# A change to a kernel

A Trainium2 kernel in raw Bass. Each change is traced through the code before it is run; then its result is given, and at the end why.

## The inputs

From the reference program:

~~~python
kernel_name = 'mk_xattn_ffn_d1_seqx_r8_15c625'
~~~

The reference program's inputs, by name, type and shape:

~~~text
x: float32 [64, 128, 128]
ctx_1024: float32 [64, 120, 128]
mask_BxS2_bf0: bool [64, 120]
L0_xattn_wq: float32 [128, 128]
L0_xattn_bq: float32 [128]
L0_xattn_wk: float32 [128, 128]
L0_xattn_bk: float32 [128]
L0_xattn_wv: float32 [128, 128]
L0_xattn_bv: float32 [128]
L0_xattn_wo: float32 [128, 128]
L0_xattn_bo: float32 [128]
L0_ffn_gate_w: float32 [128, 8]
L0_ffn_bias: float32 [8]
L0_ffn_up_w: float32 [8, 128, 512]
L0_ffn_up_b: float32 [8, 512]
L0_ffn_down_w: float32 [8, 512, 128]
L0_ffn_down_b: float32 [8, 128]
L0_ffn_sw_up: float32 [128, 512]
L0_ffn_sb_up: float32 [512]
L0_ffn_sw_down: float32 [512, 128]
L0_ffn_sb_down: float32 [128]
~~~

## The kernel

This version passes the check below. Parts that the changes do not touch are left out, as marked.

~~~python
from contextlib import ExitStack
import numpy as np
import concourse.bass as bass
from concourse import mybir
F32 = mybir.dt.float32
F32R = mybir.dt.float32r
BF16 = mybir.dt.bfloat16
U8 = mybir.dt.uint8
I32 = mybir.dt.int32
ALU = mybir.AluOpType
ACT = mybir.ActivationFunctionType
AX = mybir.AxisListType
NB, LQ, LK, D = 64, 128, 120, 128
NE, FF = 8, 512
GB = 4
NG = NB // GB
T = GB * LQ
TK = GB * LK
BIG = float(2.0 ** 100)
EPS = 1e-5
SCALE = float(1.0 / np.sqrt(8.0))
TOK = NB * LQ
NT = 2 * TOK // T + NE - 1
REGION = TOK + T
XROWS = NE * REGION + (NE - 1) * T
RW = 140
R_W, R_F, R_ID, R_PAD = 128, 136, 137, 138
WW = 2064
W_UPL, W_DNH, W_DNL, W_UPB, W_DNB, W_F, W_OH = 512, 1024, 1536, 2048, 2052, 2053, 2056
TAIL_SLOT = 4.2
PORTIONS = ((0, 2), (2, 4), (4, 6), (6, 8), (8, 10), (10, 12), (12, 14), (14, 15), (15, 16))
NPOR = len(PORTIONS)
PORTION_OF = [p for p, (a, z) in enumerate(PORTIONS) for _ in range(a, z)]
PB = 4 * max(z - a for a, z in PORTIONS)
NRB = 4
EARLY = 6
TILES = ([("shared", n) for n in range(EARLY)] + [("routed", r) for r in range(NT)]
         + [("shared", n) for n in range(EARLY, NG)])
R0 = EARLY
LATE0 = EARLY + NT
FIN0 = LATE0 + 3
NX, NP, RG, NWT, NXT, NWS, NYO, NF = 5, 8, 5, 4, 3, 4, 3, 5
C_ID, C_TRIL, C_PRIO, C_MJ, C_SEL, C_EPS = 0, 128, 256, 264, 268, 272
C_BASE, C_TAU, C_EO, C_REG, C_TOK, C_PAD, C_N = 274, 282, 322, 331, 340, 404, 408
KB = LK // 4
HW = 9
HEAD_AT = (0, 23, 46, 96)
RANK, SCAN = 18, 5
# ... lines 49 to 64 left out
def mask_constants():
    c = np.zeros((4, 32, 4, 128), np.float32)
    key = KB * np.arange(4)[None, :, None] + np.arange(KB)[:, None, None]
    c[:, 0:KB] = np.where(key > np.arange(128), -BIG, 0.0)
    c[:, KB] = 1.0
    one = np.zeros((4, 32, 32), np.float32)
    one[:, 0:KB, 0:KB] = np.eye(KB)
    return c.reshape(128, 512), one.reshape(128, 32)
def stage_order():
    plan = []
    def at(slot, stage, n, i=0):
        time = 7.0 * slot if slot <= 64 else 448 + TAIL_SLOT * (slot - 64)
        plan.append((time, len(plan), stage, n, i))
# ... lines 78 to 124 left out
    for after, stage in ((.1, "x1st"), (.1, "ln2"), (2.0, "rs2"), (3.0, "nb2"), (3.2, "xh2"), (5.0, "x2T"), (6.0, "x2Ts"), (7.0, "router")):
# ... lines 126 to 147 left out
        for (stage, i), after in zip((("er", 0), ("route", 0), ("route", 1), ("route", 2), ("rank", 0), ("place", 0)), steps):
# ... lines 149 to 151 left out
    t0, step = end - 0.5, 1.6
    for ti, (kind, n) in enumerate(TILES):
        def on(k, stage, i=0, ti=ti):
            plan.append((t0 + step * (4 * ti + k), len(plan), stage, ti, i))
# ... lines 156 to 168 left out
        on(8.7, "yT")
        if kind == "routed":
            on(8.8, "yo")
            on(8.9, "send")
        elif ti < FIN0:
            on(8.8, "yo")
    waiting = [n for kind, n in TILES[:FIN0] if kind == "shared"]
    late, f, done = list(range(FIN0, len(TILES))), 0, []
    while waiting or late:
        time = t0 + step * 4 * LATE0 + 27.0 + 4.0 * f
        if late and (not waiting or t0 + step * (4 * late[0] + 8.8) <= time):
            key = ("finT", late.pop(0))
        elif waiting:
            key = ("finE", waiting.pop(0))
        if key[0] == "finT":
            time = max(time, t0 + step * (4 * key[1] + 8.8))
        done.append(time)
        load = done[f - NF + 1] + .45 if f >= NF - 1 else t0 + step * (4 * LATE0 + 9) + .01 * f
        plan.append((load, len(plan), "f_load", f, 0))
        plan.append((time - 1.5, len(plan), "fsum", f, 0))
        plan.append((time, len(plan), *key, 0))
        plan.append((time + .5, len(plan), "out", f, 0))
        f += 1
    return [(s, n, i) for _, _, s, n, i in sorted(plan)]
EMPTIES = {"xT": ("xTs", 1), "k": ("k", 1), "q": ("q", 1), "V": ("V", 1), "A": ("max", 4), "nmT": ("nmTs", 1),
           "B": ("exp", 4), "PV": ("us", 1), "tz": ("norm", 1), "tO": ("oTs", 1), "wo": ("x1", 1), "x2T": ("x2Ts", 1), "router": ("router", 1),
           "rank": ("place", 1), "up": ("gelu", 1), "down": ("ye", 1), "t_xT": ("t_xs", 1), "yT": ("yo", 1), "bo": ("bo", 1), "vis": ("vis", 1)}
def bank_table(order):
    scores, others, table = [(i, None) for i in range(5)], [(i, None) for i in range(5, 8)], {}
    freed_by = {v: k for k, (v, _) in EMPTIES.items()}
    freed_by["finT"] = "yT"
    tiles = False
    def pool(stage):
        return scores if tiles or stage in ("A", "B") else others
    for stage, n, i in [("vis", 0, 0), ("bo", 0, 0)] + order:
        if stage == "up" and not tiles:
            tiles = True
            scores += others
        if stage in EMPTIES and not (stage == "down" and i):
            table[stage, n, i] = [pool(stage).pop(0) for _ in range(EMPTIES[stage][1])]
        if stage in freed_by:
            by_half = stage in ("max", "exp")
            had = (freed_by[stage], n, i // 2 if by_half else i)
            for g, (b, _) in enumerate(table.get(had, [])):
                if not by_half or g // 2 == i % 2:
                    pool(had[0]).append((b, had + (g,)))
    return table
def xattn_moe_kernel(nc, x, ctxT, mask, maskT, wqT, wkT, wvT, woT, bqT, bkT, bvT, bo, gate_w, gbias,
                     up_w, down_w, wtail, sw_up, sb_upT, sw_down, sb_downT, consts, causal, unit, out):
    m_dram = nc.dram_tensor("m_scratch", (NB, LK), BF16, kind="Internal").ap()
    x1_dram = nc.dram_tensor("x1_scratch", (TOK, D), F32, kind="Internal").ap()
    xs_dram = nc.dram_tensor("xs_scratch", (XROWS, RW), F32, kind="Internal").ap()
    y_dram = nc.dram_tensor("y_scratch", (2 * TOK + NT * T, D), F32, kind="Internal").ap()
    w_dram = nc.dram_tensor("w_scratch", (NE * 128, WW), F32, kind="Internal").ap()
    order = stage_order()
    bank_of = bank_table(order)
    fins = [(s, n) for s, n, _ in order if s in ("finT", "finE")]
    fin_of = {key: f for f, key in enumerate(fins)}
    def fin_group(f):
        stage, ti = fins[f]
        return TILES[ti][1] if stage == "finT" else ti
    with ExitStack() as ctx:
        def sb(name, shape, dt=F32):
            return ctx.enter_context(nc.sbuf_tensor(name, shape, dt))
        def sem(name):
            return ctx.enter_context(nc.semaphore(name))
        def f(ap):
            return ap.bitcast(F32)
        banks = [ctx.enter_context(nc.psum_tensor(f"bank{i}", [128, 512], F32)) for i in range(8)]
        con = sb("con", [128, C_N])
        ident = con[:, C_ID:C_ID + 128]
# ... lines 240 to 250 left out
        vis = sb("vis", [128, NB], BF16)
# ... lines 252 to 287 left out
        x2t = sb("x2t", [128, NG, T])
# ... lines 289 to 318 left out
        shb = sb("shb", [128, 8])
# ... lines 320 to 322 left out
        ws_ = [sb(f"ws{i}", [128, 4]) for i in range(NWS)]
        ti_ = [sb(f"ti{i}", [128, 4], I32) for i in range(NWS)]
        second = sb("second", [128, 4])
        place = sb("place", [128, 4])
        am = sb("am", [128, 4])
        ar = sb("ar", [128, 4])
        tiny = sb("tiny", [128, 4])
        gf_ = [sb(f"gf{i}", [128, T]) for i in range(2)]
        ye_ = [sb(f"ye{i}", [128, T]) for i in range(2)]
        xh_ = [sb(f"xh{i}", [128, T], F32R) for i in range(2)]
        xl_ = [sb(f"xl{i}", [128, T], F32R) for i in range(2)]
        gh_ = [sb(f"gh{i}", [128, T], F32R) for i in range(RG)]
        gl_ = [sb(f"gl{i}", [128, T], F32R) for i in range(3)]
        with ExitStack() as attention:
            def asb(name, shape, dt=F32):
                return attention.enter_context(nc.sbuf_tensor(name, shape, dt))
# ... lines 339 to 345 left out
        def room(name, floats, used):
            if floats > used:
                sb(name, [128, floats - used])
        xt_ = [sb(f"xt{i}", [128, 4, RW]) for i in range(NXT)]
        wt_ = [sb("wt0", [128, WW], F32R)]
        fx_ = [sb(f"fx{i}", [128, GB, 128]) for i in range(2)]
        room("room_k", 2 * 16 * (LK + LQ), NXT * 4 * RW + WW + 2 * T)
        yo_ = [sb(f"yo{i}", [128, 4, 128]) for i in range(NYO)]
        fa_ = [sb(f"fa{i}", [128, GB, 128]) for i in range(NF)]
        room("room_v", 2 * 16 * 128, (NYO + NF) * T)
        fx_ += [sb(f"fx{i}", [128, GB, 128]) for i in range(2, NF)]
        fb_ = [sb(f"fb{i}", [128, GB, 128]) for i in range(NF)]
# ... lines 358 to 368 left out
        d_x1 = [sem(f"d_x1_{i}") for i in range(NX)]
# ... lines 370 to 372 left out
        d_y = [sem(f"d_y{i}") for i in range(NYO)]
        d_sc = [sem(f"d_sc{i}") for i in range(NRB)]
        d_t = [sem(f"d_t{i}") for i in range(NXT)]
        d_wt = [sem(f"d_wt{i}") for i in range(NWT)]
        d_f = [sem(f"d_f{i}") for i in range(NF)]
        d_out = [sem(f"d_out{i}") for i in range(NF)]
        p_set, p_tiny, p_vz, p_kb, p_qb, p_rs1, p_rs2, p_xb, p_cut, p_wl, p_lo, p_fs = map(
            sem, ("p_set", "p_tiny", "p_vz", "p_kb", "p_qb", "p_rs1", "p_rs2", "p_xb", "p_cut", "p_wl", "p_lo", "p_fs"))
# ... lines 381 to 386 left out
        v_xl, v_id2, v_wm, v_ws, v_lo, v_ye, v_yo, v_fa, v_fin = map(
            sem, ("v_xl", "v_id2", "v_wm", "v_ws", "v_lo", "v_ye", "v_yo", "v_fa", "v_fin"))
        a_xh1, a_xT, a_K, a_Q, a_V, a_ex, a_U, a_oc, a_oT, a_xh2, a_x2T, a_er, a_wh, a_xh, a_ge, a_hi = map(
            sem, ("a_xh1", "a_xT", "a_K", "a_Q", "a_V", "a_ex", "a_U", "a_oc", "a_oT", "a_xh2", "a_x2T", "a_er", "a_wh", "a_xh", "a_ge", "a_hi"))
        m_vis, m_bo, m_xT, m_K, m_Q, m_V, m_A, m_nT, m_B, m_PV, m_tz, m_tO, m_wo, m_x2T, m_rt, m_rk = map(
            sem, ("m_vis", "m_bo", "m_xT", "m_K", "m_Q", "m_V", "m_A", "m_nT", "m_B", "m_PV", "m_tz", "m_tO", "m_wo", "m_x2T", "m_rt", "m_rk"))
        m_tx, m_up, m_dn, m_yT = map(sem, ("m_tx", "m_up", "m_dn", "m_yT"))
        def scattered(p):
            return 16 * sum(2 * GB * (z - a) for q, (a, z) in enumerate(PORTIONS) if q < p and q % NRB == p % NRB)
        block = ctx.enter_context(nc.Block())
        @block.sync
        def _(e):
            def load_x(n):
                e.dma_start(x_[n % NX][:, :, :], x[GB * n:GB * n + GB].rearrange("b q d -> q b d")).then_inc(d_x[n % NX], 16)
            def load_m(n):
                for g in range(4):
                    e.dma_start(mrow_[n % 2][32 * g + KB:32 * g + KB + 1, :, :, :],
                                m_dram[GB * n:GB * n + GB].rearrange("b (c k) -> b c k", c=4).unsqueeze(0)).then_inc(d_m[n % 2], 16)
            def load_ctx(n):
                e.dma_start(cx_[n % 2][:, :], ctxT[:, TK * n:TK * n + TK]).then_inc(d_cx[n % 2], 16)
# ... lines 407 to 432 left out
            for stage, n, i in order:
# ... lines 434 to 480 left out
                elif stage == "t_load":
# ... lines 482 to 492 left out
                    row = e.value_load(tab[0:1, r:r + 1], min_val=0, max_val=XROWS - T)
                    e.dma_start(xt_[r % NXT][:, :, :], xs_dram[bass.ds(row, T)].rearrange("(p c) w -> p c w", c=4)).then_inc(d_t[r % NXT], 16)
                elif stage == "t_loadw":
                    r = TILES[n][1]
                    if r == 0:
                        e.wait_ge(d_wst, 16 * NE)
                        e.wait_ge(d_wtl, 16)
                        e.wait_ge(a_xh2, GB * NG)
                        for q in range(NX):
                            e.wait_ge(d_x1[q], 16 * ((NG - 1 - q) // NX + 1))
                    if r >= NWT:
                        e.wait_ge(v_ye, n - NWT + 1)
                    row = e.value_load(tab[0:1, NT + r:NT + r + 1], min_val=0, max_val=128 * (NE - 1))
                    e.dma_start(f(wt_[r % NWT][:, :]), w_dram[bass.ds(row, 128)]).then_inc(d_wt[r % NWT], 16)
                elif stage == "f_load":
                    ff, g = n, fin_group(n)
                    if ff == 0:
                        for q in range(NYO):
                            e.wait_ge(d_y[q], 64 * ((NT - 1 - q) // NYO + 1))
                        for r in range(NX):
                            e.wait_ge(d_x1[r], 16 * ((NG - 1 - r) // NX + 1))
                    if ff >= NF:
                        e.wait_ge(d_out[ff % NF], 16 * (ff // NF))
                        e.wait_ge(v_fin, 5 * (ff - NF + 1))
                    for c, dst in enumerate((fa_, fb_)):
                        e.dma_start(dst[ff % NF][:, :, :], y_dram[TOK * c + T * g:TOK * c + T * g + T]
                                    .rearrange("(b q) d -> q b d", b=GB)).then_inc(d_f[ff % NF], 16)
                    e.dma_start(fx_[ff % NF][:, :, :], x1_dram[T * g:T * g + T].rearrange("(b q) d -> q b d", b=GB)).then_inc(d_f[ff % NF], 16)
                elif stage == "out":
                    ff, g = n, fin_group(n)
                    e.wait_ge(v_fin, 5 * (ff + 1))
                    e.dma_start(out[GB * g:GB * g + GB].rearrange("b q d -> q b d"), fx_[ff % NF][:, :, :]).then_inc(d_out[ff % NF], 16)
            for r in range(NF):
                e.wait_ge(d_out[r], 16 * ((NG - 1 - r) // NF + 1))
        @block.scalar
        def _(e):
            e.wait_ge(d_con, 16)
            e.wait_ge(d_small, 160)
            for stage, n, i in order:
# ... lines 532 to 616 left out
                elif stage == "t_xs":
# ... lines 618 to 620 left out
                    if kind == "routed":
                        e.wait_ge(m_tx, r + 1)
                        src = banks[bank_of["t_xT", n, 0][0][0]][:, :]
                    else:
# ... lines 625 to 627 left out
                elif stage == "gelu":
                    e.wait_ge(m_up, k + 1)
                    if k == 0:
                        e.wait_ge(d_sh, 32)
                    if k >= 2:
                        if k - 2 >= 4 * FIN0:
                            e.wait_ge(p_lo, k - 2 - 4 * FIN0 + 1)
                        else:
                            e.wait_ge(v_lo, k - 1)
                    kind, r = TILES[n]
                    bias = f(wt_[r % NWT][:, W_UPB + i:W_UPB + i + 1]) if kind == "routed" else shb[:, i:i + 1]
                    e.activation(gf_[k % 2][:, :], banks[bank_of["up", n, i][0][0]][:, :], ACT.Gelu, bias=bias).then_inc(a_ge, 1)
                elif stage == "hi":
                    e.wait_ge(a_ge, k + 1)
                    if k >= RG:
                        e.wait_ge(m_dn, k - RG + 1)
                    e.activation(gh_[k % RG][:, :], gf_[k % 2][:, :], ACT.Copy).then_inc(a_hi, 1)
        @block.vector
        def _(e):
            def layer_norm_stats(n, src, stats, agg, var, s_st, s_ag, s_ve, s_rs, s_nb):
                e.wait_ge(s_nb, n)
                for b in range(GB):
                    e.bn_stats(stats[:, b, :], src[:, b, :]).then_inc(s_st, 1)
                e.wait_ge(s_st, 4 * (n + 1))
                for b in range(GB):
                    e.bn_aggr(agg[:, b, :], stats[:, b, :]).then_inc(s_ag, 1)
                e.wait_ge(s_ag, 4 * (n + 1))
                e.wait_ge(s_rs, n)
                e.tensor_scalar(var[:, :], agg[:, :, 1], EPS, None, ALU.add).then_inc(s_ve, 1)
# ... lines 657 to 687 left out
            for stage, n, i in order:
# ... lines 689 to 749 left out
                elif stage == "route":
                    a, z = GB * PORTIONS[n][0], GB * PORTIONS[n][1]
                    N = z - a
                    r0 = RANK * n
                    def bc(v):
                        return v[:, 0:N].unsqueeze(2).to_broadcast([128, N, NE])
                    prio = con[:, C_PRIO:C_PRIO + 8].unsqueeze(1).to_broadcast([128, N, NE])
                    S1, S2, EQ, M = s1[:, 0:N, :], s2[:, 0:N, :], eq[:, 0:N, :], Mb[:, 0:N, :]
                    def first_of(at, src, m, pm, hot):
                        e.wait_ge(v_top, r0 + at)
                        e.tensor_reduce(m[:, 0:N], src, AX.X, ALU.max).then_inc(v_top, 1)
                        e.wait_ge(v_top, r0 + at + 1)
                        e.tensor_tensor(EQ, src, bc(m), ALU.is_equal).then_inc(v_top, 1)
                        e.wait_ge(v_top, r0 + at + 2)
                        e.tensor_tensor(EQ, EQ, prio, ALU.mult).then_inc(v_top, 1)
                        e.wait_ge(v_top, r0 + at + 3)
                        e.tensor_reduce(pm[:, 0:N], EQ, AX.X, ALU.max).then_inc(v_top, 1)
                        e.wait_ge(v_top, r0 + at + 4)
                        e.tensor_tensor(oh[:, hot, 0:N, :], EQ, bc(pm), ALU.is_equal).then_inc(v_top, 1)
# ... lines 769 to 799 left out
                elif stage == "place":
                    a, z = GB * PORTIONS[n][0], GB * PORTIONS[n][1]
                    N = z - a
# ... lines 803 to 869 left out
                elif stage == "t_w":
                    r = TILES[n][1]
                    e.wait_ge(d_t[r % NXT], 16 * (r // NXT + 1))
                    e.wait_ge(d_wt[r % NWT], 16 * (r // NWT + 1))
                    e.wait_ge(v_ws, r)
                    e.tensor_tensor(wtmp[:, :, :], xt_[r % NXT][:, :, R_W:R_W + 8],
                                    f(wt_[r % NWT][:, W_OH:W_OH + 8]).unsqueeze(1).to_broadcast([128, 4, NE]), ALU.mult).then_inc(v_wm, 1)
                    e.tensor_scalar(second[:, :], xt_[r % NXT][:, :, R_F], f(wt_[r % NWT][:, W_F:W_F + 1]), float(TOK),
                                    ALU.not_equal, ALU.mult).then_inc(v_wm, 1)
                    e.scalar_tensor_tensor(out=place[:, :], in0=xt_[r % NXT][:, :, R_PAD], scalar=float(T * r), in1=xt_[r % NXT][:, :, R_ID],
                                           op0=ALU.mult, op1=ALU.add).then_inc(v_wm, 1)
                    e.wait_ge(v_wm, 3 * (r + 1))
                    if r >= NWS:
                        e.wait_ge(v_yo, R0 + r - NWS + 1)
                        e.wait_ge(d_y[(r - NWS) % NYO], 64 * ((r - NWS) // NYO + 1))
                    e.tensor_tensor(ti_[r % NWS][:, :], place[:, :], second[:, :], ALU.add).then_inc(v_id2, 1)
                    e.tensor_reduce(ws_[r % NWS][:, :], wtmp[:, :, :], AX.X, ALU.add).then_inc(v_ws, 1)
                elif stage == "lo" and n < FIN0:
                    e.wait_ge(a_hi, k + 1)
                    if k == 3:
                        e.wait_ge(m_B, 4 * NB)
                    if k >= RG:
                        e.wait_ge(m_dn, k - RG + 1)
                    e.tensor_tensor(gl_[k % RG][:, :], gf_[k % 2][:, :], f(gh_[k % RG][:, :]), ALU.subtract).then_inc(v_lo, 1)
                elif stage == "ye":
                    kind, r = TILES[n]
                    bk = banks[bank_of["down", n, 0][0][0]]
                    e.wait_ge(m_dn, 4 * (n + 1))
                    if n > 1:
                        e.wait_ge(m_yT, n - 1)
                    if kind == "routed":
                        e.tensor_scalar(ye_[n % 2][:, :], bk[:, :], f(wt_[r % NWT][:, W_DNB:W_DNB + 1]), None, ALU.add).then_inc(v_ye, 1)
                    else:
                        e.tensor_scalar(ye_[n % 2][:, :], bk[:, :], shb[:, 4:5], 0.1, ALU.add, ALU.mult).then_inc(v_ye, 1)
                elif stage == "yo":
                    kind, r = TILES[n]
                    bk = banks[bank_of["yT", n, 0][0][0]][:, :].rearrange("p (c h) -> p c h", c=4)
                    e.wait_ge(m_yT, n + 1)
                    if kind == "routed":
                        if r == 0:
                            e.wait_ge(m_PV, NB)
                        if r >= NYO:
                            e.wait_ge(d_y[r % NYO], 64 * (r // NYO))
                        e.wait_ge(v_ws, r + 1)
                        e.tensor_tensor(yo_[r % NYO][:, :, :], bk, ws_[r % NWS][:, :].unsqueeze(2).to_broadcast([128, 4, 128]), ALU.mult).then_inc(v_yo, 1)
                    else:
                        e.tensor_copy(x2t[:, r, :].rearrange("p (c h) -> p c h", c=4), bk).then_inc(v_yo, 1)
                elif stage in ("finT", "finE"):
                    ff = fin_of[stage, n]
                    fa, fx = fa_[ff % NF], fx_[ff % NF]
                    e.wait_ge(p_fs, ff + 1)
                    e.wait_ge(d_f[ff % NF], 48 * (ff // NF + 1))
                    if stage == "finT":
                        e.wait_ge(m_yT, n + 1)
                        own = banks[bank_of["yT", n, 0][0][0]][:, :].rearrange("p (c h) -> p c h", c=4)
                    else:
                        own = x2t[:, fin_group(ff), :].rearrange("p (c h) -> p c h", c=4)
                    e.tensor_tensor(fa[:, :, :], own, fa[:, :, :], ALU.add).then_inc(v_fa, 1)
                    e.wait_ge(v_fa, ff + 1)
                    e.wait_ge(v_fin, 5 * ff)
                    e.tensor_reduce(am[:, :], fa[:, :, :], AX.X, ALU.max, apply_absolute_value=True).then_inc(v_fin, 1)
                    e.wait_ge(v_fin, 5 * ff + 1)
                    e.wait_ge(p_tiny, 1)
                    e.tensor_tensor(am[:, :], am[:, :], tiny[:, :], ALU.add).then_inc(v_fin, 1)
                    e.wait_ge(v_fin, 5 * ff + 2)
                    e.reciprocal(ar[:, :], am[:, :]).then_inc(v_fin, 1)
                    e.wait_ge(v_fin, 5 * ff + 3)
                    e.tensor_tensor(fa[:, :, :], fa[:, :, :], ar[:, :].unsqueeze(2).to_broadcast([128, GB, 128]), ALU.mult).then_inc(v_fin, 1)
                    e.wait_ge(v_fin, 5 * ff + 4)
                    e.tensor_tensor(fx[:, :, :], fa[:, :, :], fx[:, :, :], ALU.add).then_inc(v_fin, 1)
        @block.gpsimd
        def _(e):
            e.memset(onesb[:, :], 1.0).then_inc(p_set, 1)
            e.memset(nhalf[:, :], -0.5).then_inc(p_set, 1)
            e.memset(tiny[:, :], 1e-6).then_inc(p_tiny, 1)
            e.memset(padc[:, :, :], 0.0).then_inc(p_set, 1)
            e.wait_ge(p_set, 3)
            e.memset(padc[:, :, R_F:R_F + 1], -1.0).then_inc(p_set, 1)
            e.memset(padc[:, :, R_PAD:R_PAD + 1], 1.0).then_inc(p_set, 1)
            e.memset(cA[:, 0:4], 0.0).then_inc(p_set, 1)
            e.memset(cB[:, 0:4], 0.0).then_inc(p_set, 1)
            e.memset(cum[:, 0:1], 0.0).then_inc(p_set, 1)
            e.memset(cum[:, NE + 1:NE + 2], 1e6).then_inc(p_set, 1)
            for i in range(2):
                e.memset(kblk_[i][:, :, :, :], 0.0).then_inc(p_kb, 1)
            for i in range(2):
                e.memset(vm_[i][:, :, :, :], 0.0).then_inc(p_vz, 1)
                e.wait_ge(p_vz, 2 * i + 1)
                e.memset(vm_[i][:, :, :, :].rearrange("p b g (j s) -> p (b g j) s", s=32)[:, :, 8:9], 1.0).then_inc(p_vz, 1)
# ... lines 959 to 962 left out
            for stage, n, i in order:
# ... lines 964 to 993 left out
                elif stage == "scatter":
# ... lines 995 to 1002 left out
                    for c in range(2):
                        e.indirect_dma_start(xs_dram, bass.IndirectOffsetOnAxis(ap=idx[:, c, i:i + 1], axis=0), rows[:, i, :],
                                             None).then_inc(d_sc[n % NRB], 16)
                elif stage == "send":
                    r = TILES[n][1]
                    e.wait_ge(v_yo, n + 1)
                    e.wait_ge(v_id2, r + 1)
                    for c in range(4):
                        e.indirect_dma_start(y_dram, bass.IndirectOffsetOnAxis(ap=ti_[r % NWS][:, c:c + 1], axis=0),
                                             yo_[r % NYO][:, c, :], None).then_inc(d_y[r % NYO], 16)
                elif stage == "fsum":
                    ff = n
                    e.wait_ge(d_f[ff % NF], 48 * (ff // NF + 1))
                    e.tensor_tensor(fa_[ff % NF][:, :, :], fa_[ff % NF][:, :, :], fb_[ff % NF][:, :, :], ALU.add).then_inc(p_fs, 1)
                elif stage == "lo" and n >= FIN0:
                    e.wait_ge(a_hi, k + 1)
                    if k >= RG:
                        e.wait_ge(m_dn, k - RG + 1)
                    e.tensor_tensor(gl_[k % RG][:, :], gf_[k % 2][:, :], f(gh_[k % RG][:, :]), ALU.subtract).then_inc(p_lo, 1)
        @block.tensor
        def _(e):
            def emptied(had):
                if had is None:
                    return
                stage, n, i, g = had
                t = GB * n + i
                if stage == "vis":
                    e.wait_ge(v_poi, 2)
                elif stage == "bo":
                    e.wait_ge(v_bob, 1)
                elif stage == "xT":
                    e.wait_ge(a_xT, n + 1)
                elif stage == "k":
                    e.wait_ge(a_K, n + 1)
                elif stage == "q":
                    e.wait_ge(a_Q, n + 1)
                elif stage == "V":
                    e.wait_ge(a_V, n + 1)
                elif stage == "A":
                    e.wait_ge(v_mx, 4 * t + g + 1)
                elif stage == "nmT":
                    e.wait_ge(v_nT, n + 1)
                elif stage == "B":
                    e.wait_ge(a_ex, 4 * t + g + 1)
                elif stage == "PV":
                    e.wait_ge(a_U, t + 1)
                elif stage == "tz":
                    e.wait_ge(v_on, t + 1)
                elif stage == "tO":
                    e.wait_ge(a_oT, t + 1)
                elif stage == "wo":
                    e.wait_ge(v_x1, t + 1)
                elif stage == "x2T":
                    e.wait_ge(a_x2T, n + 1)
                elif stage == "router":
                    e.wait_ge(v_z, n + 1)
                elif stage == "rank":
                    e.wait_ge(v_pos, SCAN * n + 2)
                elif stage == "up":
                    e.wait_ge(a_ge, 4 * n + i + 1)
                elif stage == "down":
                    e.wait_ge(v_ye, n + 1)
                elif stage == "t_xT":
                    e.wait_ge(v_xl, n + 1)
                elif stage == "yT" and n < FIN0:
                    e.wait_ge(v_yo, n + 1)
                elif stage == "yT":
                    e.wait_ge(v_fa, fin_of["finT", n] + 1)
            def take(stage, n, i):
                (b, had), = bank_of[stage, n, i]
                emptied(had)
                return banks[b]
            bk = take("vis", 0, 0)
            e.wait_ge(v_vis, 1)
            e.wait_ge(v_id, 1)
            e.wait_ge(p_set, 1)
            e.matmul(bk[:, 0:64], trilb[0:LK, :], vis[0:LK, :], start=True, stop=True)
            e.matmul(bk[:, 64:128], onesb[0:LK, :], vis[0:LK, :], start=True, stop=True, skip_group_check=True).then_inc(m_vis, 1)
            bk = take("bo", 0, 0)
            e.wait_ge(d_small, 160)
            e.matmul(bk[:, 0:128], bv[:, 0:1].to_broadcast([128, 128]), wo[:, :], start=True, stop=True).then_inc(m_bo, 1)
            e.wait_ge(d_con, 16)
            for stage, n, i in order:
# ... lines 1086 to 1187 left out
                elif stage == "rank":
                    bk = take(stage, n, i)
                    N = GB * (PORTIONS[n][1] - PORTIONS[n][0])
                    M = Mb[:, 0:N, :].rearrange("p b e -> p (b e)")
# ... lines 1192 to 1204 left out
                elif stage == "up":
# ... lines 1206 to 1212 left out
                    if k == 0:
                        e.wait_ge(p_wl, 2 * (NE + 1))
                    xh, xl = xh_[n % 2][:, :], xl_[n % 2][:, :]
                    e.matmul(bk[:, :], w[:, 128 * i:128 * i + 128], xh, start=True, stop=False)
                    e.matmul(bk[:, :], w[:, 128 * i:128 * i + 128], xl, start=False, stop=False)
                    e.matmul(bk[:, :], w[:, W_UPL + 128 * i:W_UPL + 128 * i + 128], xh, start=False, stop=True).then_inc(m_up, 1)
                elif stage == "down":
                    kind, r = TILES[n]
                    bk = take(stage, n, i) if i == 0 else bk_down
                    bk_down = bk
                    w = wt_[r % NWT] if kind == "routed" else wsh
                    e.wait_ge(a_hi, k + 1)
                    if n >= FIN0:
                        e.wait_ge(p_lo, k + 1 - 4 * FIN0)
                    else:
                        e.wait_ge(v_lo, k + 1)
                    h, l = gh_[k % RG][:, :], gl_[k % RG][:, :]
                    e.matmul(bk[:, :], w[:, W_DNH + 128 * i:W_DNH + 128 * i + 128], h, start=(i == 0), stop=False)
                    e.matmul(bk[:, :], w[:, W_DNL + 128 * i:W_DNL + 128 * i + 128], h, start=False, stop=False)
                    e.matmul(bk[:, :], w[:, W_DNH + 128 * i:W_DNH + 128 * i + 128], l, start=False, stop=(i == 3)).then_inc(m_dn, 1)
                elif stage == "yT":
                    bk = take(stage, n, i)
                    e.wait_ge(v_ye, n + 1)
                    for c in range(4):
                        ins = e.transpose(bk[:, 128 * c:128 * c + 128], ye_[n % 2][:, 128 * c:128 * c + 128], ident)
                    ins.then_inc(m_yT, 1)
def kernel(**inputs):
    import concourse.bacc as bacc
    from concourse.bass_utils import run_bass_kernel_spmd
    def a(name):
        return np.asarray(inputs[name])
    def c(v):
        return np.ascontiguousarray(v)
    mask = c(a("mask_BxS2_bf0")).view(np.uint8)
    wtail = np.zeros((NE, 128, WW - W_UPB), np.float32)
    wtail[:, :, 0:4] = a("L0_ffn_up_b").reshape(NE, 4, 128).transpose(0, 2, 1)
    wtail[:, :, 4] = a("L0_ffn_down_b")
    wtail[:, :, W_F - W_UPB] = 8.0 - np.arange(NE)[:, None]
    wtail[:, :, W_OH - W_UPB:W_OH - W_UPB + NE] = np.eye(NE)[:, None, :]
    by_head = np.arange(128).reshape(4, 4, 8).transpose(0, 2, 1).reshape(128)
    arrays = {
        "x": c(a("x")),
        "ctxT": c(a("ctx_1024").transpose(2, 0, 1).reshape(D, NB * LK)),
        "mask": mask.view(np.int32),
        "maskT": c(mask.T).view(np.int32),
        "wqT": c(a("L0_xattn_wq").T[:, by_head]),
        "wkT": c(a("L0_xattn_wk").T[:, by_head]),
        "wvT": c(a("L0_xattn_wv").T),
        "woT": c(a("L0_xattn_wo").T),
        "bqT": c(a("L0_xattn_bq")[by_head].reshape(128, 1)),
        "bkT": c(a("L0_xattn_bk")[by_head].reshape(128, 1)),
        "bvT": c(a("L0_xattn_bv").reshape(128, 1)),
        "bo": c(a("L0_xattn_bo")),
        "gate_w": c(a("L0_ffn_gate_w")),
        "gbias": c(a("L0_ffn_bias")),
        "up_w": c(a("L0_ffn_up_w")),
        "down_w": c(a("L0_ffn_down_w").reshape(NE, 4, 128, D).transpose(0, 2, 1, 3).reshape(NE, 128, FF)),
        "wtail": wtail.reshape(NE * 128, WW - W_UPB),
        "sw_up": c(a("L0_ffn_sw_up")),
        "sb_upT": c(a("L0_ffn_sb_up").reshape(4, 128).T),
        "sw_down": c(a("L0_ffn_sw_down").reshape(4, 128, D).transpose(1, 0, 2).reshape(128, FF)),
        "sb_downT": c(a("L0_ffn_sb_down").reshape(128, 1)),
        "consts": constants(),
        "causal": mask_constants()[0],
        "unit": mask_constants()[1],
    }
    nc = bacc.Bacc("TRN2", target_bir_lowering=False, num_devices=1)
    feeds, args = {}, []
    for name, v in arrays.items():
        feeds[f"in_{name}"] = v
        args.append(nc.dram_tensor(f"in_{name}", v.shape, mybir.dt.from_np(v.dtype), kind="ExternalInput").ap())
    args.append(nc.dram_tensor("out_0", (NB, LQ, D), F32, kind="ExternalOutput").ap())
    xattn_moe_kernel(nc, *args)
    r = run_bass_kernel_spmd(nc, [feeds], core_ids=[0])
    return r.results[0]["out_0"]
~~~

## The check

Each version is built for the chip and then run in the instruction-level simulator with its race detector on. The run must end, and the outputs must be finite and agree with the reference within bounds. A version can fail by a data race, a semaphore race, a deadlock, NaN or inf, wrong values, a read of memory that it has not written, or a refusal by the build. The simulator fills memory that was never written with NaN and refuses most reads of bytes that still belong to an earlier tile.

## Change 1, to the kernel above

~~~diff
--- before.py
+++ after.py
@@ -38,7 +38,8 @@
          + [("shared", n) for n in range(EARLY, NG)])
 R0 = EARLY
 LATE0 = EARLY + NT
-FIN0 = LATE0 + 3
+FINS = [ti for ti, (kind, _) in enumerate(TILES) if kind == "shared"]
+FIN_FROM, FIN_STEP, FIN_STEP_LAST = 20.0, 3.6, 2.6
 NX, NP, RG, NWT, NXT, NWS, NYO, NF = 5, 8, 5, 4, 3, 4, 3, 5
 C_ID, C_TRIL, C_PRIO, C_MJ, C_SEL, C_EPS = 0, 128, 256, 264, 268, 272
 C_BASE, C_TAU, C_EO, C_REG, C_TOK, C_PAD, C_N = 274, 282, 322, 331, 340, 404, 408
@@ -166,37 +167,28 @@
             on(c + 1.4, "lo", c)
             on(c + 4.1, "down", c)
         on(7.6, "ye")
-        on(8.7, "yT")
         if kind == "routed":
+            on(8.7, "yT")
             on(8.8, "yo")
             on(8.9, "send")
-        elif ti < FIN0:
-            on(8.8, "yo")
-    waiting = [n for kind, n in TILES[:FIN0] if kind == "shared"]
-    late, f, done = list(range(FIN0, len(TILES))), 0, []
-    while waiting or late:
-        time = t0 + step * 4 * LATE0 + 27.0 + 4.0 * f
-        if late and (not waiting or t0 + step * (4 * late[0] + 8.8) <= time):
-            key = ("finT", late.pop(0))
-        elif waiting:
-            key = ("finE", waiting.pop(0))
-        if key[0] == "finT":
-            time = max(time, t0 + step * (4 * key[1] + 8.8))
+    done, last = [], t0 + step * 4 * len(TILES)
+    for f, ti in enumerate(FINS):
+        time = done[-1] + (FIN_STEP if done[-1] < last else FIN_STEP_LAST) if f else t0 + step * 4 * LATE0 + FIN_FROM
+        time = max(time, t0 + step * (4 * ti + 9.0))
         done.append(time)
-        load = done[f - NF + 1] + .45 if f >= NF - 1 else t0 + step * (4 * LATE0 + 9) + .01 * f
+        load = done[f - NF] + .45 if f >= NF else t0 + step * (4 * LATE0 + 9) + .01 * f
+        plan.append((load if f >= NF else load - 20, len(plan), "f_x", f, 0))
         plan.append((load, len(plan), "f_load", f, 0))
-        plan.append((time - 1.5, len(plan), "fsum", f, 0))
-        plan.append((time, len(plan), *key, 0))
+        plan.append((time - .4, len(plan), "sum", f, 0))
+        plan.append((time, len(plan), "fin", f, 0))
         plan.append((time + .5, len(plan), "out", f, 0))
-        f += 1
     return [(s, n, i) for _, _, s, n, i in sorted(plan)]
 EMPTIES = {"xT": ("xTs", 1), "k": ("k", 1), "q": ("q", 1), "V": ("V", 1), "A": ("max", 4), "nmT": ("nmTs", 1),
            "B": ("exp", 4), "PV": ("us", 1), "tz": ("norm", 1), "tO": ("oTs", 1), "wo": ("x1", 1), "x2T": ("x2Ts", 1), "router": ("router", 1),
-           "rank": ("place", 1), "up": ("gelu", 1), "down": ("ye", 1), "t_xT": ("t_xs", 1), "yT": ("yo", 1), "bo": ("bo", 1), "vis": ("vis", 1)}
+           "rank": ("place", 1), "up": ("gelu", 1), "down": ("ye", 1), "t_xT": ("t_xs", 1), "yT": ("yo", 1), "sum": ("fin", 1), "bo": ("bo", 1), "vis": ("vis", 1)}
 def bank_table(order):
     scores, others, table = [(i, None) for i in range(5)], [(i, None) for i in range(5, 8)], {}
     freed_by = {v: k for k, (v, _) in EMPTIES.items()}
-    freed_by["finT"] = "yT"
     tiles = False
     def pool(stage):
         return scores if tiles or stage in ("A", "B") else others
@@ -222,11 +214,8 @@
     w_dram = nc.dram_tensor("w_scratch", (NE * 128, WW), F32, kind="Internal").ap()
     order = stage_order()
     bank_of = bank_table(order)
-    fins = [(s, n) for s, n, _ in order if s in ("finT", "finE")]
-    fin_of = {key: f for f, key in enumerate(fins)}
     def fin_group(f):
-        stage, ti = fins[f]
-        return TILES[ti][1] if stage == "finT" else ti
+        return TILES[FINS[f]][1]
     with ExitStack() as ctx:
         def sb(name, shape, dt=F32):
             return ctx.enter_context(nc.sbuf_tensor(name, shape, dt))
@@ -326,7 +315,6 @@
         place = sb("place", [128, 4])
         am = sb("am", [128, 4])
         ar = sb("ar", [128, 4])
-        tiny = sb("tiny", [128, 4])
         gf_ = [sb(f"gf{i}", [128, T]) for i in range(2)]
         ye_ = [sb(f"ye{i}", [128, T]) for i in range(2)]
         xh_ = [sb(f"xh{i}", [128, T], F32R) for i in range(2)]
@@ -376,21 +364,21 @@
         d_wt = [sem(f"d_wt{i}") for i in range(NWT)]
         d_f = [sem(f"d_f{i}") for i in range(NF)]
         d_out = [sem(f"d_out{i}") for i in range(NF)]
-        p_set, p_tiny, p_vz, p_kb, p_qb, p_rs1, p_rs2, p_xb, p_cut, p_wl, p_lo, p_fs = map(
-            sem, ("p_set", "p_tiny", "p_vz", "p_kb", "p_qb", "p_rs1", "p_rs2", "p_xb", "p_cut", "p_wl", "p_lo", "p_fs"))
+        p_set, p_vz, p_kb, p_qb, p_rs1, p_rs2, p_xb, p_cut, p_wl = map(
+            sem, ("p_set", "p_vz", "p_kb", "p_qb", "p_rs1", "p_rs2", "p_xb", "p_cut", "p_wl"))
         v_set, v_id, v_bob, v_km, v_vis, v_poi = map(sem, ("v_set", "v_id", "v_bob", "v_km", "v_vis", "v_poi"))
         v_st1, v_ag1, v_ve1, v_nb1, v_st2, v_ag2, v_ve2, v_nb2 = map(
             sem, ("v_st1", "v_ag1", "v_ve1", "v_nb1", "v_st2", "v_ag2", "v_ve2", "v_nb2"))
         v_mx, v_nh, v_nm, v_nT, v_rc, v_on, v_x1, v_z = map(
             sem, ("v_mx", "v_nh", "v_nm", "v_nT", "v_rc", "v_on", "v_x1", "v_z"))
         v_top, v_pos, v_idx, v_pad, v_bar, v_tab = map(sem, ("v_top", "v_pos", "v_idx", "v_pad", "v_bar", "v_tab"))
-        v_xl, v_id2, v_wm, v_ws, v_lo, v_ye, v_yo, v_fa, v_fin = map(
-            sem, ("v_xl", "v_id2", "v_wm", "v_ws", "v_lo", "v_ye", "v_yo", "v_fa", "v_fin"))
+        v_xl, v_id2, v_wm, v_ws, v_lo, v_ye, v_yo, v_fin = map(
+            sem, ("v_xl", "v_id2", "v_wm", "v_ws", "v_lo", "v_ye", "v_yo", "v_fin"))
         a_xh1, a_xT, a_K, a_Q, a_V, a_ex, a_U, a_oc, a_oT, a_xh2, a_x2T, a_er, a_wh, a_xh, a_ge, a_hi = map(
             sem, ("a_xh1", "a_xT", "a_K", "a_Q", "a_V", "a_ex", "a_U", "a_oc", "a_oT", "a_xh2", "a_x2T", "a_er", "a_wh", "a_xh", "a_ge", "a_hi"))
         m_vis, m_bo, m_xT, m_K, m_Q, m_V, m_A, m_nT, m_B, m_PV, m_tz, m_tO, m_wo, m_x2T, m_rt, m_rk = map(
             sem, ("m_vis", "m_bo", "m_xT", "m_K", "m_Q", "m_V", "m_A", "m_nT", "m_B", "m_PV", "m_tz", "m_tO", "m_wo", "m_x2T", "m_rt", "m_rk"))
-        m_tx, m_up, m_dn, m_yT = map(sem, ("m_tx", "m_up", "m_dn", "m_yT"))
+        m_tx, m_up, m_dn, m_yT, m_fs = map(sem, ("m_tx", "m_up", "m_dn", "m_yT", "m_fs"))
         def scattered(p):
             return 16 * sum(2 * GB * (z - a) for q, (a, z) in enumerate(PORTIONS) if q < p and q % NRB == p % NRB)
         block = ctx.enter_context(nc.Block())
@@ -504,23 +492,28 @@
                         e.wait_ge(v_ye, n - NWT + 1)
                     row = e.value_load(tab[0:1, NT + r:NT + r + 1], min_val=0, max_val=128 * (NE - 1))
                     e.dma_start(f(wt_[r % NWT][:, :]), w_dram[bass.ds(row, 128)]).then_inc(d_wt[r % NWT], 16)
+                elif stage == "f_x":
+                    ff, g = n, fin_group(n)
+                    if ff == 0:
+                        e.wait_ge(d_t[(NT - 1) % NXT], 16 * ((NT - 1) // NXT + 1))
+                        for r in range(NX):
+                            e.wait_ge(d_x1[r], 16 * ((NG - 1 - r) // NX + 1))
+                    if ff >= NF:
+                        e.wait_ge(d_out[ff % NF], 16 * (ff // NF))
+                    e.dma_start(fx_[ff % NF][:, :, :], x1_dram[T * g:T * g + T].rearrange("(b q) d -> q b d", b=GB)).then_inc(d_f[ff % NF], 16)
                 elif stage == "f_load":
                     ff, g = n, fin_group(n)
                     if ff == 0:
                         for q in range(NYO):
                             e.wait_ge(d_y[q], 64 * ((NT - 1 - q) // NYO + 1))
-                        for r in range(NX):
-                            e.wait_ge(d_x1[r], 16 * ((NG - 1 - r) // NX + 1))
                     if ff >= NF:
-                        e.wait_ge(d_out[ff % NF], 16 * (ff // NF))
-                        e.wait_ge(v_fin, 5 * (ff - NF + 1))
+                        e.wait_ge(m_fs, ff - NF + 1)
                     for c, dst in enumerate((fa_, fb_)):
                         e.dma_start(dst[ff % NF][:, :, :], y_dram[TOK * c + T * g:TOK * c + T * g + T]
                                     .rearrange("(b q) d -> q b d", b=GB)).then_inc(d_f[ff % NF], 16)
-                    e.dma_start(fx_[ff % NF][:, :, :], x1_dram[T * g:T * g + T].rearrange("(b q) d -> q b d", b=GB)).then_inc(d_f[ff % NF], 16)
                 elif stage == "out":
                     ff, g = n, fin_group(n)
-                    e.wait_ge(v_fin, 5 * (ff + 1))
+                    e.wait_ge(v_fin, 7 * (ff + 1))
                     e.dma_start(out[GB * g:GB * g + GB].rearrange("b q d -> q b d"), fx_[ff % NF][:, :, :]).then_inc(d_out[ff % NF], 16)
             for r in range(NF):
                 e.wait_ge(d_out[r], 16 * ((NG - 1 - r) // NF + 1))
@@ -630,10 +623,7 @@
                     if k == 0:
                         e.wait_ge(d_sh, 32)
                     if k >= 2:
-                        if k - 2 >= 4 * FIN0:
-                            e.wait_ge(p_lo, k - 2 - 4 * FIN0 + 1)
-                        else:
-                            e.wait_ge(v_lo, k - 1)
+                        e.wait_ge(v_lo, k - 1)
                     kind, r = TILES[n]
                     bias = f(wt_[r % NWT][:, W_UPB + i:W_UPB + i + 1]) if kind == "routed" else shb[:, i:i + 1]
                     e.activation(gf_[k % 2][:, :], banks[bank_of["up", n, i][0][0]][:, :], ACT.Gelu, bias=bias).then_inc(a_ge, 1)
@@ -880,11 +870,11 @@
                                            op0=ALU.mult, op1=ALU.add).then_inc(v_wm, 1)
                     e.wait_ge(v_wm, 3 * (r + 1))
                     if r >= NWS:
-                        e.wait_ge(v_yo, R0 + r - NWS + 1)
+                        e.wait_ge(v_yo, r - NWS + 1)
                         e.wait_ge(d_y[(r - NWS) % NYO], 64 * ((r - NWS) // NYO + 1))
                     e.tensor_tensor(ti_[r % NWS][:, :], place[:, :], second[:, :], ALU.add).then_inc(v_id2, 1)
                     e.tensor_reduce(ws_[r % NWS][:, :], wtmp[:, :, :], AX.X, ALU.add).then_inc(v_ws, 1)
-                elif stage == "lo" and n < FIN0:
+                elif stage == "lo":
                     e.wait_ge(a_hi, k + 1)
                     if k == 3:
                         e.wait_ge(m_B, 4 * NB)
@@ -895,53 +885,41 @@
                     kind, r = TILES[n]
                     bk = banks[bank_of["down", n, 0][0][0]]
                     e.wait_ge(m_dn, 4 * (n + 1))
-                    if n > 1:
-                        e.wait_ge(m_yT, n - 1)
                     if kind == "routed":
-                        e.tensor_scalar(ye_[n % 2][:, :], bk[:, :], f(wt_[r % NWT][:, W_DNB:W_DNB + 1]), None, ALU.add).then_inc(v_ye, 1)
+                        if r > 1:
+                            e.wait_ge(m_yT, r - 1)
+                        e.tensor_scalar(ye_[r % 2][:, :], bk[:, :], f(wt_[r % NWT][:, W_DNB:W_DNB + 1]), None, ALU.add).then_inc(v_ye, 1)
                     else:
-                        e.tensor_scalar(ye_[n % 2][:, :], bk[:, :], shb[:, 4:5], 0.1, ALU.add, ALU.mult).then_inc(v_ye, 1)
+                        e.tensor_scalar(x2t[:, r, :], bk[:, :], shb[:, 4:5], 0.1, ALU.add, ALU.mult).then_inc(v_ye, 1)
                 elif stage == "yo":
-                    kind, r = TILES[n]
+                    r = TILES[n][1]
                     bk = banks[bank_of["yT", n, 0][0][0]][:, :].rearrange("p (c h) -> p c h", c=4)
-                    e.wait_ge(m_yT, n + 1)
-                    if kind == "routed":
-                        if r == 0:
-                            e.wait_ge(m_PV, NB)
-                        if r >= NYO:
-                            e.wait_ge(d_y[r % NYO], 64 * (r // NYO))
-                        e.wait_ge(v_ws, r + 1)
-                        e.tensor_tensor(yo_[r % NYO][:, :, :], bk, ws_[r % NWS][:, :].unsqueeze(2).to_broadcast([128, 4, 128]), ALU.mult).then_inc(v_yo, 1)
-                    else:
-                        e.tensor_copy(x2t[:, r, :].rearrange("p (c h) -> p c h", c=4), bk).then_inc(v_yo, 1)
-                elif stage in ("finT", "finE"):
-                    ff = fin_of[stage, n]
-                    fa, fx = fa_[ff % NF], fx_[ff % NF]
-                    e.wait_ge(p_fs, ff + 1)
-                    e.wait_ge(d_f[ff % NF], 48 * (ff // NF + 1))
-                    if stage == "finT":
-                        e.wait_ge(m_yT, n + 1)
-                        own = banks[bank_of["yT", n, 0][0][0]][:, :].rearrange("p (c h) -> p c h", c=4)
-                    else:
-                        own = x2t[:, fin_group(ff), :].rearrange("p (c h) -> p c h", c=4)
-                    e.tensor_tensor(fa[:, :, :], own, fa[:, :, :], ALU.add).then_inc(v_fa, 1)
-                    e.wait_ge(v_fa, ff + 1)
-                    e.wait_ge(v_fin, 5 * ff)
-                    e.tensor_reduce(am[:, :], fa[:, :, :], AX.X, ALU.max, apply_absolute_value=True).then_inc(v_fin, 1)
-                    e.wait_ge(v_fin, 5 * ff + 1)
-                    e.wait_ge(p_tiny, 1)
-                    e.tensor_tensor(am[:, :], am[:, :], tiny[:, :], ALU.add).then_inc(v_fin, 1)
-                    e.wait_ge(v_fin, 5 * ff + 2)
+                    e.wait_ge(m_yT, r + 1)
+                    if r == 0:
+                        e.wait_ge(m_PV, NB)
+                    if r >= NYO:
+                        e.wait_ge(d_y[r % NYO], 64 * (r // NYO))
+                    e.wait_ge(v_ws, r + 1)
+                    e.tensor_tensor(yo_[r % NYO][:, :, :], bk, ws_[r % NWS][:, :].unsqueeze(2).to_broadcast([128, 4, 128]), ALU.mult).then_inc(v_yo, 1)
+                elif stage == "fin":
+                    ff = n
+                    bk = banks[bank_of["sum", n, 0][0][0]][:, :].rearrange("p (b h) -> p b h", b=GB)
+                    fx = fx_[ff % NF]
+                    e.wait_ge(m_fs, ff + 1)
+                    e.wait_ge(v_fin, 7 * ff)
+                    e.tensor_reduce(am[:, :], bk, AX.X, ALU.max, apply_absolute_value=True).then_inc(v_fin, 1)
+                    e.wait_ge(v_fin, 7 * ff + 1)
+                    e.tensor_scalar(am[:, :], am[:, :], 1e-6, None, ALU.add).then_inc(v_fin, 1)
+                    e.wait_ge(v_fin, 7 * ff + 2)
                     e.reciprocal(ar[:, :], am[:, :]).then_inc(v_fin, 1)
-                    e.wait_ge(v_fin, 5 * ff + 3)
-                    e.tensor_tensor(fa[:, :, :], fa[:, :, :], ar[:, :].unsqueeze(2).to_broadcast([128, GB, 128]), ALU.mult).then_inc(v_fin, 1)
-                    e.wait_ge(v_fin, 5 * ff + 4)
-                    e.tensor_tensor(fx[:, :, :], fa[:, :, :], fx[:, :, :], ALU.add).then_inc(v_fin, 1)
+                    e.wait_ge(v_fin, 7 * ff + 3)
+                    for b in range(GB):
+                        e.scalar_tensor_tensor(out=fx[:, b, :], in0=bk[:, b, :], scalar=ar[:, b:b + 1], in1=fx[:, b, :],
+                                               op0=ALU.mult, op1=ALU.add).then_inc(v_fin, 1)
         @block.gpsimd
         def _(e):
             e.memset(onesb[:, :], 1.0).then_inc(p_set, 1)
             e.memset(nhalf[:, :], -0.5).then_inc(p_set, 1)
-            e.memset(tiny[:, :], 1e-6).then_inc(p_tiny, 1)
             e.memset(padc[:, :, :], 0.0).then_inc(p_set, 1)
             e.wait_ge(p_set, 3)
             e.memset(padc[:, :, R_F:R_F + 1], -1.0).then_inc(p_set, 1)
@@ -1005,20 +983,11 @@
                                              None).then_inc(d_sc[n % NRB], 16)
                 elif stage == "send":
                     r = TILES[n][1]
-                    e.wait_ge(v_yo, n + 1)
+                    e.wait_ge(v_yo, r + 1)
                     e.wait_ge(v_id2, r + 1)
                     for c in range(4):
                         e.indirect_dma_start(y_dram, bass.IndirectOffsetOnAxis(ap=ti_[r % NWS][:, c:c + 1], axis=0),
                                              yo_[r % NYO][:, c, :], None).then_inc(d_y[r % NYO], 16)
-                elif stage == "fsum":
-                    ff = n
-                    e.wait_ge(d_f[ff % NF], 48 * (ff // NF + 1))
-                    e.tensor_tensor(fa_[ff % NF][:, :, :], fa_[ff % NF][:, :, :], fb_[ff % NF][:, :, :], ALU.add).then_inc(p_fs, 1)
-                elif stage == "lo" and n >= FIN0:
-                    e.wait_ge(a_hi, k + 1)
-                    if k >= RG:
-                        e.wait_ge(m_dn, k - RG + 1)
-                    e.tensor_tensor(gl_[k % RG][:, :], gf_[k % 2][:, :], f(gh_[k % RG][:, :]), ALU.subtract).then_inc(p_lo, 1)
         @block.tensor
         def _(e):
             def emptied(had):
@@ -1064,10 +1033,10 @@
                     e.wait_ge(v_ye, n + 1)
                 elif stage == "t_xT":
                     e.wait_ge(v_xl, n + 1)
-                elif stage == "yT" and n < FIN0:
-                    e.wait_ge(v_yo, n + 1)
                 elif stage == "yT":
-                    e.wait_ge(v_fa, fin_of["finT", n] + 1)
+                    e.wait_ge(v_yo, TILES[n][1] + 1)
+                elif stage == "sum":
+                    e.wait_ge(v_fin, 7 * (n + 1))
             def take(stage, n, i):
                 (b, had), = bank_of[stage, n, i]
                 emptied(had)
@@ -1222,20 +1191,29 @@
                     bk_down = bk
                     w = wt_[r % NWT] if kind == "routed" else wsh
                     e.wait_ge(a_hi, k + 1)
-                    if n >= FIN0:
-                        e.wait_ge(p_lo, k + 1 - 4 * FIN0)
-                    else:
-                        e.wait_ge(v_lo, k + 1)
+                    e.wait_ge(v_lo, k + 1)
                     h, l = gh_[k % RG][:, :], gl_[k % RG][:, :]
                     e.matmul(bk[:, :], w[:, W_DNH + 128 * i:W_DNH + 128 * i + 128], h, start=(i == 0), stop=False)
                     e.matmul(bk[:, :], w[:, W_DNL + 128 * i:W_DNL + 128 * i + 128], h, start=False, stop=False)
                     e.matmul(bk[:, :], w[:, W_DNH + 128 * i:W_DNH + 128 * i + 128], l, start=False, stop=(i == 3)).then_inc(m_dn, 1)
                 elif stage == "yT":
                     bk = take(stage, n, i)
+                    r = TILES[n][1]
                     e.wait_ge(v_ye, n + 1)
                     for c in range(4):
-                        ins = e.transpose(bk[:, 128 * c:128 * c + 128], ye_[n % 2][:, 128 * c:128 * c + 128], ident)
+                        ins = e.transpose(bk[:, 128 * c:128 * c + 128], ye_[r % 2][:, 128 * c:128 * c + 128], ident)
                     ins.then_inc(m_yT, 1)
+                elif stage == "sum":
+                    bk = take(stage, n, i)
+                    own = x2t[:, fin_group(n), :]
+                    e.wait_ge(v_ye, FINS[n] + 1)
+                    e.wait_ge(d_f[n % NF], 48 * (n // NF + 1))
+                    e.matmul(bk[:, :], ident, fa_[n % NF][:, :, :].rearrange("p b h -> p (b h)"), start=True, stop=False, skip_group_check=True)
+                    e.matmul(bk[:, :], ident, fb_[n % NF][:, :, :].rearrange("p b h -> p (b h)"), start=False, stop=False, skip_group_check=True)
+                    for b in range(GB):
+                        ins = e.matmul(bk[:, 128 * b:128 * b + 128], own[:, 128 * b:128 * b + 128], ident, start=False, stop=(b == GB - 1),
+                                       skip_group_check=True)
+                    ins.then_inc(m_fs, 1)
 def kernel(**inputs):
     import concourse.bacc as bacc
     from concourse.bass_utils import run_bass_kernel_spmd
~~~

### Trace

1. Hunks in diff order:
- Constants: `FIN0` goes; `FINS` (indices of shared tiles) and the `FIN_*` timings come.
- `stage_order`: `yT`/`yo` only for routed tiles. `finT`/`finE`/`fsum` are replaced by `f_x`, `f_load`, `sum`, `fin`, `out`, with new load times.
- `EMPTIES`/`bank_table`: `sum` holds one bank until `fin`; the `finT` entry goes.
- `fin_group` reads `FINS`. `tiny`, `p_tiny`, `p_lo`, `p_fs`, `v_fa` go; `m_fs` comes.
- Sync: `f_x` loads `fx_`; `f_load` loads `fa_`, `fb_`; `out` waits on 7 per fin.
- Scalar: `gelu` always waits on `v_lo`.
- Vector: `t_w` wait recounted; `lo` for all tiles; `ye` writes `ye_[r % 2]` or `x2t`; `yo` routed only; `fin` reads PSUM.
- GpSimd: `send` waits on `v_yo` at r+1; `fsum` and its `lo` go.
- Tensor: `emptied` recounted; `down` waits on `v_lo`; `yT` uses r; new `sum`.

2. Sizes of the schedule. NG = 64 // 4 = 16, T = 512, TOK = 8192, NT = 2*8192/512 + 7 = 39. `TILES` is 6 shared, 39 routed, 10 shared, so 55 entries. LATE0 = 45. `FINS` is [0..5, 45..54], 16 entries, so ff runs 0..15 with NF = 5.

3. Do `v_yo` and `m_yT` still count correctly? Only routed tiles increment either, in r order. `yo` waits `m_yT` r+1, `send` waits `v_yo` r+1, `t_w` waits r-NWS+1, and `emptied` waits `TILES[n][1] + 1`. For r = 0 that is 1; for r = 38 it is 39. `ye` at r = 2 waits `m_yT` >= 1, so the transposes of `ye_[0]` by tile r = 0 are done. The counts agree.

4. Does `v_ye` still count all tiles? Both branches increment it in n order, and `yT`, `emptied("down")` and `t_loadw` wait n+1 or n-NWT+1. `sum` waits `FINS[n] + 1`: 1 for ff = 0, 46 for ff = 6, 55 for ff = 15. Correct.

5. Does the shared `ye` overwrite `x2t[:, r, :]` too soon? The shared tile's `t_xs` makes xh and xl from it, the up matmuls use those, and `ye` waits `m_dn` at 4*(n+1), which lies behind them. Closed through that chain. The layout stays D on partitions, tokens on the free axis.

6. Is `v_lo` right for k up to 219? All `lo` stages are now on Vector, k in order, and `gelu` k waits k-1, i.e. `lo` of k-2. `down` waits k+1. Nothing else increments it.

7. `sum` on the PE. `ident` and `fa_` are fp32; the output is 512 fp32 columns, one bank. The first matmul has start=True over the whole bank, and later ones add. `own[:, 128b:...]` as stationary with `ident` moving gives own.T, tokens on partitions, which matches `(b q) d -> q b d`. Legal and correct.

8. `fin` on Vector: `tensor_reduce` from PSUM, increment 1; add, 2; reciprocal, 3; four `scalar_tensor_tensor`, up to 7. Each has one PSUM tensor input and one SBUF input. `ar` is awaited by `v_fin` 7*ff+3. `fx` landed because `m_fs` lies behind `d_f` >= 48. The next `sum` on that bank waits `v_fin` 7*(n+1). Clean.

9. `d_f` arithmetic. Per ff: `f_x` adds 16, `f_load` adds 32, total 48. For ff = 5, any increment follows `d_out` or `m_fs` of ff = 0, both after the PE passed 48. No mixed fill.

10. Can the sync queue run in the order the plan gives? Within sync, `f_x` for ff >= NF waits:
`e.wait_ge(d_out[ff % NF], 16 * (ff // NF))`.
For ff = 5 this is `d_out[0] >= 16`. The only incrementer of `d_out[0]` up to there is `out` of ff = 0, whose `dma_start` is also in the sync block. So `out` 0 must come before `f_x` 5 in the plan.

11. Times. `load = done[f - NF] + .45 if f >= NF`. For f = 5: load = done[0] + .45. `f_x` is appended at `load if f >= NF`, so done[0] + .45. `out` of f = 0 is appended at `time + .5` = done[0] + .5. `sorted(plan)` sorts on time first, so `f_x` 5 precedes `out` 0. With `FIN_FROM` = 20, done[0] = t0 + 1.6*4*45 + 20 = t0 + 308, or the max with t0 + 14.4, so t0 + 308; the gap .05 does not vanish in floats. t0 is common to both.

12. Was the old load time different? It was `done[f - NF + 1] + .45`: for f = 5, done[1] + .45, which was after done[0] + .5, as done steps by some units. The index moved down by one, but the `d_out` wait stayed.

13. Could another path raise `d_out[0]`? The printed uses are the wait in `f_x`, the `then_inc` in `out`, and the final waits. No other engine has an `out` branch printed, and the same sync sequencer runs its instructions in order, so it stands at the wait before it reaches `out` 0. The `f_load` of ff = 5 has only an `m_fs` wait, which would be satisfiable at that point; the `f_x` ahead of it is what blocks.

14. Does execution get there? `f_x` 0 at done-independent time t0 + 302.4 - 20 = t0 + 282.4 waits for the last `t_load` (n = 44, whose base is t0 + 281.6). Its offset is left out, and a prefetch offset is expected to be negative. `f_load` 0 waits on `d_y`, incremented by `send`, on GpSimd; those sends do not depend on later sync work once tiles are loaded. Then `sum` 0 and `fin` 0 run, `v_fin` reaches 7, but `out` 0 is never issued. Even if something earlier stuck, the result would be the same kind.

15. Aliasing of `fx_` with the attention buffers: `f_x` 0 no longer waits for all `d_y`, only for the last tile load and `d_x1`. The attention buffers and the `t_load` waits are left out, so this cannot be settled here; the last load depends on releases from late tiles, far past attention.

16. Bank pool: 8 banks in one pool with `sum` held for .4 units, and shared tiles no longer holding `yT`. Demand does not visibly grow, so an empty `pop(0)` is not indicated.

17. Weighing: the queue order in step 11 is certain on every schedule. Sync waits on `d_out[0]` for a DMA that stands behind the wait in its own stream. The fx aliasing is only possible. Forecast: the run hangs.

Verdict before the run: it deadlocks (chance of passing: 3 in 100).

### Result

The version deadlocked.

~~~text
DeadlockException: Deadlock detected!
simulate(): machine quiescent with 29 timeline(s) still parked — deadlock:
  Core 0: SP waits for an instruction of its own.
  Core 0: SP is stuck at I-1902 (DMACopy, kernel.py:503): d_out0 (Sem149) is 0 and must be >= 16. SP I-1907 (DMACopy, kernel.py:517) would add 16, but comes 3 instructions after this wait, on the same engine; 3 more instructions would add to it.
  Core 0: DVE is stuck at I-9405 (EventSemaphore, just before kernel.py:910): m_fs (Sem235) is 5 and must be >= 6. PE I-18949 (Matmult, kernel.py:1214) would add 1, but comes 5 instructions after I-18944, where PE is stuck; 10 more instructions would add to it.
  Core 0: PE is stuck at I-18944 (Matmult, kernel.py:1211): d_f0 (Sem144) is 48 and must be >= 96. SP I-1902 (DMACopy, kernel.py:503) would add 16, but SP is stuck at it; 8 more instructions would add to i
~~~

## Trying a fix

Steps 10 and 11 found it: SP is stuck at I-1902, where d_out0 is 0 and must be >= 16, and I-1907, three instructions later, is `out` 0. The load time must exceed done[f - NF] + .5; moving it keeps the `fx_` reuse guard and the five buffers.

~~~diff
--- before.py
+++ after.py
@@ -177,5 +177,5 @@
         time = max(time, t0 + step * (4 * ti + 9.0))
         done.append(time)
-        load = done[f - NF] + .45 if f >= NF else t0 + step * (4 * LATE0 + 9) + .01 * f
+        load = done[f - NF] + .55 if f >= NF else t0 + step * (4 * LATE0 + 9) + .01 * f
         plan.append((load if f >= NF else load - 20, len(plan), "f_x", f, 0))
         plan.append((load, len(plan), "f_load", f, 0))
~~~

With .55, `out` of ff - 5 stands before `f_x` and `f_load` of ff on SP, and the `sum` and `fin` they need stand earlier still. No wait, count or buffer changes. `sum` of ff comes at least 13 units later in the plan, so no new cycle arises. A numerical fault in the PSUM sum, or a race that the hang hid in the later rounds of `fx_`, remains possible but unlikely. Chance of passing: 91 in 100.

The patched version passed the check.

The run confirms that no deadlock, race or wrong value was left in this check; the patched version was not run on a chip. The patch cures the fault and gives up only a little of the early place of `f_x` and `f_load`. "must exceed" is too strong: at exactly `.5` the tie falls to `len(plan)`, where `out` of ff - 5 is smaller. By the code, moving `f_x` alone would also do (not run), since `f_load` of a later round waits on `m_fs` and not on `d_out`.

## Why change 1 failed

The rule comes from the code and the message: one in-order instruction stream cannot pass a wait whose only increments stand later in it. Before the change the index `f - NF + 1` kept the load behind the store. A chip would hang too (not run): the Trainium skill's page "Debugging Trainium Hangs" lists unsatisfiable semaphore waits as a cause of hangs.

The trace in hindsight. Steps 10 and 11 decided it, with 13 ruling out another incrementer; all three hold. The message shows that execution reached `fin` 5, so the doubt in step 14 about getting there is settled. Step 14's prefetch offset of the last `t_load` was a guess on left-out lines. Step 15 rested on left-out lines as well; the patched version keeps those waits and passed, so the race detector found nothing there; it was not run on a chip. Step 16's bank supply is settled, as the bank table was formed without an empty pool.

To carry over. When a hand-timed plan moves a buffer's reload, compare its sort time with that of the store whose semaphore it waits on; if both are issued from one queue, the store must sort first.
